# First condition block kept in fp32: its gate logits, token-major transposes and hi/lo split rescheduled, and one shared-weight low part moved to GpSimd

A Trainium2 kernel in raw Bass, reviewed for correctness before it was run.

## The reference

~~~python
import numpy as np
import jax
import jax.numpy as jnp
def _softmax(x, axis=-1):
    return jax.nn.softmax(x, axis=axis)
def _gelu(x):
    return jax.nn.gelu(x, approximate=True)
def _silu(x):
    return jax.nn.silu(x)
def _sigmoid(x):
    return jax.nn.sigmoid(x)
def _layernorm(x, axis=-1, eps=1e-05):
    m = jnp.mean(x, axis=axis, keepdims=True)
    v = jnp.var(x, axis=axis, keepdims=True)
    return (x - m) / jnp.sqrt(v + eps)
def _scatter_add(tgt, idx, src, axis=0):
    return tgt.at[idx].add(src)
def _segment_sum(src, seg, n):
    return jax.ops.segment_sum(src, seg, n)
kernel_name = 'mk_adaln_ffn_d1_seqx_r8_6b32dc'
def setup_inputs(seed: int=0):
    np.random.seed(seed)
    _w = jnp.asarray
    def _rec_inputs():
        import jax
        import jax.numpy as jnp
        _rk = jax.random.key(seed)
        x = -0.000125 + 0.9999 * jax.random.normal(jax.random.fold_in(_rk, 1), (4, 256, 256), jnp.float32)
        _lenS = 256 - jax.random.randint(jax.random.fold_in(_rk, 7), (4,), 0, max(1, 256 // 4) + 1, jnp.int32)
        _lenS2 = 256 - jax.random.randint(jax.random.fold_in(_rk, 8), (4,), 0, max(1, 256 // 4) + 1, jnp.int32)
        itok_B_0_15 = jax.random.randint(jax.random.fold_in(_rk, 11), (4,), 0, 16, jnp.int32)
        return (x, itok_B_0_15)
    x, itok_B_0_15 = _rec_inputs()
    def _L0_cond_setup():
        import jax, jax.numpy as jnp
        import numpy as np
        key = jax.random.key(seed)
        k1, k2, k3, k4 = jax.random.split(key, 4)
        B, S, IN, OUT, E = (64, 32, 256, 256, 16)
        bound = 1.0 / np.sqrt(IN)
        x = jax.random.normal(k1, (B, S, IN), dtype=jnp.float32)
        idx = jax.random.randint(k2, (B,), 0, E, dtype=jnp.int64)
        W = jax.random.uniform(k3, (E, IN, OUT), dtype=jnp.float32, minval=-bound, maxval=bound)
        b = jnp.full((E, OUT), 0.1, dtype=jnp.float32)
        return {'x': x, 'id': idx, 'W': W, 'b': b}
    _L0_cond_all = _L0_cond_setup()
    _L0_cond_in = {k: v for k, v in _L0_cond_all.items() if k in ('W', 'b')}
    del _L0_cond_all
    def _L0_ffn_setup():
        import jax, jax.numpy as jnp
        import numpy as np
        D = 256
        F = 176
        E = 8
        TOPK = 2
        N_SHARED = 2
        ROUTE_SCALE = 1.0
        def _swiglu(x, w1, w2, w3):
            return jax.nn.silu(x @ w1) * (x @ w3) @ w2
        key = jax.random.key(seed)
        ks = jax.random.split(key, 8)
        s = 0.02
        x = jax.random.normal(ks[0], (2, 128, D), dtype=jnp.float32)
        gate_w = jax.random.normal(ks[1], (D, E), dtype=jnp.float32) * s
        Fs = F * N_SHARED
        sw1 = jax.random.normal(ks[2], (D, Fs), dtype=jnp.float32) * s
        sw2 = jax.random.normal(ks[3], (Fs, D), dtype=jnp.float32) * s
        sw3 = jax.random.normal(ks[4], (D, Fs), dtype=jnp.float32) * s
        rw1 = jax.random.normal(ks[5], (E, D, F), dtype=jnp.float32) * s
        rw2 = jax.random.normal(ks[6], (E, F, D), dtype=jnp.float32) * s
        rw3 = jax.random.normal(ks[7], (E, D, F), dtype=jnp.float32) * s
        return {'x': x, 'gate_w': gate_w, 'sw1': sw1, 'sw2': sw2, 'sw3': sw3, 'rw1': rw1, 'rw2': rw2, 'rw3': rw3}
    _L0_ffn_all = _L0_ffn_setup()
    _L0_ffn_in = {k: v for k, v in _L0_ffn_all.items() if k in ('gate_w', 'sw1', 'sw2', 'sw3', 'rw1', 'rw2', 'rw3')}
    del _L0_ffn_all
    return {'x': x, 'itok_B_0_15': itok_B_0_15, 'L0_cond_W': _L0_cond_in['W'], 'L0_cond_b': _L0_cond_in['b'], 'L0_ffn_gate_w': _L0_ffn_in['gate_w'], 'L0_ffn_sw1': _L0_ffn_in['sw1'], 'L0_ffn_sw2': _L0_ffn_in['sw2'], 'L0_ffn_sw3': _L0_ffn_in['sw3'], 'L0_ffn_rw1': _L0_ffn_in['rw1'], 'L0_ffn_rw2': _L0_ffn_in['rw2'], 'L0_ffn_rw3': _L0_ffn_in['rw3']}
def reference(x, itok_B_0_15, L0_cond_W, L0_cond_b, L0_ffn_gate_w, L0_ffn_sw1, L0_ffn_sw2, L0_ffn_sw3, L0_ffn_rw1, L0_ffn_rw2, L0_ffn_rw3):
    import jax
    import jax.numpy as jnp
    def _L0_cond_ref(x, id, W, b):
        import jax, jax.numpy as jnp
        import numpy as np
        Wg = W[id]
        bg = b[id]
        out = jnp.einsum('bsi,bio->bso', x, Wg) + bg[:, None, :]
        return out
    def _L0_ffn_ref(x, gate_w, sw1, sw2, sw3, rw1, rw2, rw3):
        import jax, jax.numpy as jnp
        import numpy as np
        D = 256
        F = 176
        E = 8
        TOPK = 2
        N_SHARED = 2
        ROUTE_SCALE = 1.0
        def _swiglu(x, w1, w2, w3):
            return jax.nn.silu(x @ w1) * (x @ w3) @ w2
        B, T, _ = x.shape
        xf = x.reshape(-1, D)
        N = xf.shape[0]
        y = _swiglu(xf, sw1, sw2, sw3)
        scores = jax.nn.softmax(xf @ gate_w, axis=-1)
        weights, indices = jax.lax.top_k(scores, TOPK)
        weights = weights * ROUTE_SCALE
        cw = jnp.zeros((N, E), dtype=xf.dtype).at[jnp.arange(N)[:, None], indices].add(weights)
        for e in range(E):
            h = _swiglu(xf, rw1[e], rw2[e], rw3[e])
            y = y + cw[:, e:e + 1] * h
        return y.reshape(B, T, D)
    x = x + _L0_ffn_ref(_L0_cond_ref(x, itok_B_0_15, L0_cond_W, L0_cond_b), L0_ffn_gate_w, L0_ffn_sw1, L0_ffn_sw2, L0_ffn_sw3, L0_ffn_rw1, L0_ffn_rw2, L0_ffn_rw3)
    return x
_drawn_inputs = setup_inputs
def setup_inputs(seed=0):
    import zlib
    import numpy as np
    out = dict(_drawn_inputs(seed))
    spreads = {'L0_cond_b': (0.10000000149011612, 0.6)}
    factors = {'L0_cond_W': 8.0,
     'L0_ffn_gate_w': 8.0,
     'L0_ffn_sw1': 8.0,
     'L0_ffn_sw2': 8.0,
     'L0_ffn_sw3': 8.0,
     'L0_ffn_rw1': 8.0,
     'L0_ffn_rw2': 8.0,
     'L0_ffn_rw3': 8.0}
    for name, (base, spread) in spreads.items():
        noise = np.random.default_rng([zlib.crc32(name.encode()), seed]).standard_normal(out[name].shape)
        drawn = base * np.exp(spread * noise) if base else spread * noise
        out[name] = jnp.asarray(drawn.astype(out[name].dtype))
    for name, factor in factors.items():
        out[name] = (out[name] * factor).astype(out[name].dtype)
    return out
~~~

## The kernel before

This version passed the check below.

Parts that the change does not touch are left out, as marked.

~~~python
from contextlib import ExitStack
import concourse.bass as bass
from concourse import mybir
F32 = mybir.dt.float32
F32R = mybir.dt.float32r
BF16 = mybir.dt.bfloat16
I32 = mybir.dt.int32
U32 = mybir.dt.uint32
FP16 = mybir.dt.float16
ALU = mybir.AluOpType
ACT = mybir.ActivationFunctionType
AX = mybir.AxisListType
P = 128
WARM_BEFORE_X = 13
WARM_BEFORE_CONDITION = 3
WARM_BEFORE_ROWS = 6
def adaln_moe_ffn(nc, x, ids, cond_w, cond_b, gate_w, sw1, sw2, sw3, rw1, rw2, rw3, out):
    B, S, D = x.shape
    E, _, F = rw1.shape
    FS = sw1.shape[1]
    KD = D // P
    TOK = B * S
    JS = S // P
    NT = TOK // P
    TOPK = 2
    HALVES = 2
    HT = TOK // HALVES
    BH = B // HALVES
    M0 = FS % P
    NSH = -(-FS // P)
    FH = F // 2
    F2 = 2 * F
    NE = cond_b.shape[0]
    NTILE = (TOPK * TOK + E * (P - 1)) // P
    PAD = TOPK * TOK
    FIRST_SPLIT = 5
    FIRST_DOWN = 11
    HI13, LO13, ROW = 0, KD * F2, 2 * KD * F2
    ROOM = TOK + P
    PER_WORD = 8
    NWORD = -(-NTILE // PER_WORD)
    assert KD == 2 and JS == 2 and HT == 512 and BH == 2 and NSH == 3 and E == 8 and NT == 8 and FH <= P
    NBH = 8
    NBY = 4
    GW = P + 2 * E
    rows_dram = nc.dram_tensor("rows_by_expert", [E * ROOM, D], F32, kind="Internal").ap()
    y_dram = nc.dram_tensor("expert_out_by_choice_and_token", [TOPK * TOK, D], F32, kind="Internal").ap()
    with ExitStack() as ctx:
        def sb(name, shape, dt=F32):
            return ctx.enter_context(nc.sbuf_tensor(name, shape, dt))
        def sem(name):
            return ctx.enter_context(nc.semaphore(name))
# ... lines 53 to 82 left out
        gT_hi = [sb(f"gT_hi{i}", [FH, 2 * P], F32R) for i in range(2)]
        gT_lo = [sb(f"gT_lo{i}", [FH, 2 * P], F32R) for i in range(2)]
        raw2_rows = raw2[:, :, :, :].rearrange("p e c d -> p e (c d)")
        gT_f32 = [sb(f"gT_f32_{i}", [FH, 2 * P]) for i in range(2)]
        sh_raw = sb("sh_raw", [P, 2 * KD, FS])
        sh_area = sb("sh_area", [P, E * 2 * D], F32R)
        sh_hi, sh_lo = [sh_area[:, n * 2 * KD * FS:(n + 1) * 2 * KD * FS].rearrange("p (k f) -> p k f", k=2 * KD)
                        for n in range(2)]
        w2_lo = sh_area[0:FH, :].rearrange("p (e c) -> p e c", e=E)
        gate_raw = sb("gate_raw", [P, KD, E])
        turn_and_gate = sb("turn_and_gate", [P, P + 2 * GW], F32R)
        ids_bc = sb("ids_bc", [NE, B], ids.dtype)
        expert_no = sb("expert_no", [NE, 1], I32)
        one_hot = sb("one_hot", [NE, B])
        biasT = sb("biasT", [P, KD, B])
        ident = sb("ident", [P, P])
        before = sb("before", [P, P], BF16)
        tile_no = sb("tile_no", [P, NWORD * PER_WORD], I32)
        choice_and_token = sb("choice_and_token", [P, TOPK * NT], I32)
# ... lines 102 to 130 left out
        expd = sb("expd", [P, NT, E + TOPK])
        exp_sum = sb("exp_sum", [P, NT])
        exp_inv = sb("exp_inv", [P, NT])
        weight = sb("weight", [P, NT, TOPK])
        bank = [ctx.enter_context(nc.psum_tensor(f"bank{i}", [P, 512], F32)) for i in range(8)]
        xT_ps = [bank[4], bank[5], bank[6], bank[7]]
        h_ps = [[bank[KD * b + m][:, 0:S] for m in range(KD)] for b in range(B)]
        bias_ps = bank[7]
        htok_ps = bank
        rank_ps = bank[0][:, 0:72].rearrange("p (t e) -> p t e", e=E)
        table_ps = bank[0][:, 72:72 + NTILE]
        scratch = bank[1]
        expert_ps = scratch[:, 0:E]
        tiles_ps = scratch[:, 16:16 + E + 1].bitcast(I32)
        tiles_to = scratch[:, 32:32 + E + 1]
        shift_step = scratch[0:1, 48:48 + E - 1]
        experts_past = scratch[0:1, 64:64 + NWORD * PER_WORD]
        start_sum = scratch[0:1, 96:96 + NWORD * PER_WORD]
        start_row = scratch[0:1, 128:128 + NWORD * PER_WORD]
        hsT_ps = [bank[4][:, 0:256], bank[5][:, 0:256]]
        gT_ps = [bank[0][0:FH, 0:256], bank[2][0:FH, 0:256]]
        up_ps = [bank[6][:, 0:F2], bank[7][:, 0:F2]]
# ... lines 153 to 170 left out
        out_stored = sem("out_stored")
        ident_ready = sem("ident_ready")
        consts_ready = sem("consts_ready")
        expert_no_ready = sem("expert_no_ready")
        dve_consts_ready = sem("dve_consts_ready")
        one_hot_ready = sem("one_hot_ready")
        xT_ready = sem("xT_ready")
        xT_f32_ready = [sem(f"xT_f32_ready{b}") for b in range(B)]
        bias_ps_ready = sem("bias_ps_ready")
        biasT_ready = sem("biasT_ready")
        h_ready = sem("h_ready")
        hT_hi_ready = sem("hT_hi_ready")
        hT_lo_ready = sem("hT_lo_ready")
        gate_hi_ready = sem("gate_hi_ready")
        gate_lo_ready = sem("gate_lo_ready")
        sh_hi_ready = sem("sh_hi_ready")
        sh_lo_pool = sem("sh_lo_pool")
        sh_lo_dve = sem("sh_lo_dve")
        htok_ready = sem("htok_ready")
        h_sb_ready = sem("h_sb_ready")
        logit_ready = sem("logit_ready")
        routing = sem("routing")
        both_ready = sem("both_ready")
# ... lines 194 to 239 left out
        def shared_rows(c):
            return M0 if c == 0 else P
        def shared_cols(c):
            return slice(FS - M0, FS) if c == 0 else slice((c - 1) * P, c * P)
        groups = [(c, h) for c in range(NSH) for h in range(HALVES)]
# ... lines 245 to 296 left out
        def _(pool):
            nc.gpsimd.memset(ident[:, :], 0.0).then_inc(ident_ready, 1)
            pool.dma_start(ids_bc[:, :], ids.to_broadcast([NE, B])).then_inc(ids_in, 16)
            nc.gpsimd.iota(expert_no[:, :], pattern=[[0, 1]], base=0, channel_multiplier=1).then_inc(expert_no_ready, 1)
            pool.wait_ge(ident_ready, 1)
            nc.gpsimd.affine_select(out=ident[:, :], in_=ident[:, :], compare_op=ALU.not_equal, fill=1.0,
                                    base=0, pattern=[[-1, P]], channel_multiplier=1).then_inc(ident_ready, 1)
            condition_in(pool, nc.gpsimd, 2)
            pool.wait_ge(ident_ready, 2)
            nc.gpsimd.tensor_copy(turn_and_gate[:, 0:P], ident[:, :])
            nc.gpsimd.tensor_copy(turn_and_gate[:, P + GW + 2 * E:], ident[:, :])
            nc.gpsimd.memset(turn_and_gate[:, GW:GW + P].bitcast(F32), 0.0).then_inc(ident_ready, 1)
            nc.gpsimd.memset(before[:, :], 1.0).then_inc(consts_ready, 1)
            nc.gpsimd.iota(row_int, pattern=[[1, P]], base=0, channel_multiplier=0).then_inc(consts_ready, 1)
            nc.gpsimd.iota(base_int[:, :], pattern=[[0, 2 * JS], [ROOM, E]], base=P, channel_multiplier=0) \
                .then_inc(consts_ready, 1)
            nc.gpsimd.iota(room_start[:, :], pattern=[[ROOM, E]], base=0, channel_multiplier=0)
            nc.gpsimd.iota(tile_no[:, :], pattern=[[1, NWORD * PER_WORD]], base=1, channel_multiplier=0)
            nc.gpsimd.iota(choice_and_token[:, :], pattern=[[TOK, TOPK], [S, B], [1, JS]], base=-PAD,
                           channel_multiplier=JS)
            pool.wait_ge(consts_ready, 3)
            nc.gpsimd.tensor_copy(row_no[:, :], row_int)
            nc.gpsimd.tensor_copy(base_row[:, :], base_int[:, :])
            nc.gpsimd.affine_select(out=before[:, :], in_=before[:, :], compare_op=ALU.is_gt, fill=0.0,
                                    base=0, pattern=[[1, P]], channel_multiplier=-1).then_inc(consts_ready, 1)
            def dispatch(b):
                pool.wait_ge(h_sb_ready, JS * (b + 1))
                pool.wait_ge(slot_ready, min(b, BH) + 1)
                for t in range(JS * b, JS * b + JS):
                    for i in range(TOPK):
                        nc.gpsimd.indirect_dma_start(
                            out=rows_dram, out_offset=bass.IndirectOffsetOnAxis(ap=slot[:, i, t:t + 1], axis=0),
                            in_=h_sb[:, t, :], in_offset=None).then_inc(dispatched, 16)
            dispatch(0)
            pool.wait_ge(sh_hi_ready, 1)
            nc.gpsimd.tensor_tensor(sh_lo[:, :, shared_cols(0)], sh_raw[:, :, shared_cols(0)],
                                    sh_hi[:, :, shared_cols(0)].bitcast(F32), ALU.subtract).then_inc(sh_lo_pool, 1)
            for b in range(1, B):
                dispatch(b)
            def scatter(j):
                if j < FIRST_DOWN:
                    pool.wait_ge(y_sb_ready, j + 1)
                else:
                    pool.wait_ge(late_y_ready, j - FIRST_DOWN + 1)
                nc.gpsimd.indirect_dma_start(
                    out=y_dram, out_offset=bass.IndirectOffsetOnAxis(ap=dest[:, j:j + 1], axis=0),
                    in_=y_sb[j % NBY], in_offset=None, bounds_check=PAD - 1, oob_is_err=False) \
                    .then_inc(scattered[j % NBY], 16)
            pool.wait_ge(dest_ready, 1)
            for j in range(NTILE):
                scatter(j)
        @block.scalar
        def _(act):
            nc.scalar.preload_act_table(ACT.Exp)
            act.dma_start(x_sb[:, 0], x_tiled[0]).then_inc(x_in[0], 16)
            act.dma_start(x_sb[:, 1], x_tiled[1]).then_inc(x_in[1], 16)
            act.dma_start(gate_raw[:, :, :], gate_w.rearrange("(k p) e -> p k e", p=P)).then_inc(gate_in, 16)
            act.dma_start(bias_rows, cond_b).then_inc(bias_in, 16)
            condition_in(act, nc.scalar, 1)
            def xT_of(b):
                act.wait_ge(xT_ready, b + 1)
                nc.scalar.copy(xT_f32[b], xT_ps[b][:, :]).then_inc(xT_f32_ready[b], 1)
            def hT_hi_of(b, m):
                act.wait_ge(h_ready, KD * b + m + 1)
                if b == 0 and m == 0:
                    act.wait_ge(biasT_ready, 1)
                nc.scalar.activation(hT_hi[:, m, b * S:(b + 1) * S], h_ps[b][m], ACT.Identity,
                                     bias=biasT[:, m, b:b + 1]).then_inc(hT_hi_ready, 1)
            def sh_hi_of(c):
                cols = shared_cols(c)
                if c == 0:
                    act.wait_ge(sh_in, 16 * 2)
                nc.scalar.copy(sh_hi[:, :, cols], sh_raw[:, :, cols]).then_inc(sh_hi_ready, 1)
            def h_out_of(t):
                act.wait_ge(logit_ready, t + 1)
                nc.scalar.copy(h_sb[:, t, :].rearrange("p (k d) -> p k d", k=KD),
                               htok_ps[t][:, 0:KD * GW].rearrange("p (k d) -> p k d", k=KD)[:, :, 0:P]) \
                    .then_inc(h_sb_ready, 1)
            def shared_silu(g):
                c, h = groups[g]
                n = shared_rows(c)
                act.wait_ge(a_ready, g + 1)
                nc.scalar.activation(sil[0:n, c, h * HT:(h + 1) * HT], sh_a[g % 3][0:n, :], ACT.Silu) \
                    .then_inc(silu_ready, 1)
            xT_of(1)
            act.wait_ge(gate_in, 16)
            nc.scalar.copy(turn_and_gate[:, P:P + 2 * GW].rearrange("p (k c) -> p k c", k=KD)[:, :, 0:E],
                           gate_raw[:, :, :]).then_inc(gate_hi_ready, 1)
            hT_hi_of(0, 0)
            hT_hi_of(0, 1)
            xT_of(2)
            h_out_of(0)
            h_out_of(1)
            hT_hi_of(1, 0)
            hT_hi_of(1, 1)
            xT_of(3)
            hT_hi_of(2, 0)
            sh_hi_of(0)
            h_out_of(2)
            h_out_of(3)
            hT_hi_of(2, 1)
            hT_hi_of(3, 0)
            sh_hi_of(1)
            hT_hi_of(3, 1)
            sh_hi_of(2)
            for t in range(NT // 2, NT):
                h_out_of(t)
            act.wait_ge(shifted_ready, 1)
            nc.scalar.activation(expd[:, :, :], expd[:, :, :], ACT.Exp).then_inc(expd_ready, 1)
            nc.scalar.preload_act_table(ACT.Silu)
            def w13_hi_of(e):
                if e == 0:
                    act.wait_ge(raw13_in, 16 * 2 * KD * (E // 2))
                nc.scalar.copy(w_all[:, e, HI13:LO13], raw13_rows[:, e, :]).then_inc(w13_hi_ready, 1)
            for g in range(len(groups)):
                shared_silu(g)
# ... lines 413 to 418 left out
            def hsT_of(j):
                act.wait_ge(hsT_ps_ready, j + 1)
                nc.scalar.copy((hsT if j < FIRST_SPLIT else hsT_hi)[j % 2][:, :], hsT_ps[j % 2]).then_inc(hsT_ready, 1)
            def sil_of(j):
                act.wait_ge(up_ready, j + 1)
                nc.scalar.activation(gt[j % 2], up_ps[j % 2][:, 0:F], ACT.Silu).then_inc(sil_ready, 1)
            def gT_of(j):
                act.wait_ge(gT_ps_ready, j + 1)
                nc.scalar.copy((gT_f32 if j < FIRST_DOWN else gT_hi)[j % 2][:, :], gT_ps[j % 2]).then_inc(gT_ready, 1)
            def w2_hi_of(e):
                if e == 0:
                    act.wait_ge(raw2_in, 16 * 2)
                nc.scalar.copy(w2_hi[:, e, :], raw2_rows[:, e, :]).then_inc(w2_hi_ready, 1)
            def late_y_of(j):
                act.wait_ge(y_ps_ready, j + 1)
                act.wait_ge(scattered[j % NBY], 16 * (j // NBY))
                nc.scalar.copy(y_sb[j % NBY], y_ps[j % 2]).then_inc(late_y_ready, 1)
            hsT_of(0)
            for s in range(NTILE + 2):
# ... lines 438 to 447 left out
            for i in range(NBY):
                act.wait_ge(scattered[i], 16 * len(range(i, NTILE, NBY)))
            read_rows(act, 1)
        @block.vector
        def _(dve):
            for j in range(PER_WORD):
                nc.vector.memset(place_of[:, :, j:j + 1], float(E ** j))
            nc.vector.memset(both[:, NT, :], 0.0)
            nc.vector.memset(zeros[:, :], 0.0).then_inc(dve_consts_ready, 1)
            def lo_part(out_lo, value, hi):
                return nc.vector.tensor_tensor(out_lo, value, hi.bitcast(F32), ALU.subtract)
            def hT_lo_of(b, m):
                dve.wait_ge(hT_hi_ready, KD * b + m + 1)
                cols = slice(b * S, (b + 1) * S)
                nc.vector.scalar_tensor_tensor(
                    out=hT_lo[:, m, cols], in0=h_ps[b][m], scalar=biasT[:, m, b:b + 1],
                    in1=hT_hi[:, m, cols].bitcast(F32), op0=ALU.add, op1=ALU.subtract).then_inc(hT_lo_ready, 1)
            def shared_gate(g):
                c, h = groups[g]
                n = shared_rows(c)
                dve.wait_ge(silu_ready, g + 1)
                dve.wait_ge(b_ready, g + 1)
# ... lines 470 to 472 left out
            steps = {}
            def step(name, instruction):
                steps[name] = len(steps) + 1
                instruction.then_inc(routing, 1)
            def after(*names):
                dve.wait_ge(routing, max(steps[name] for name in names))
            def two_highest_of(b):
                these = range(JS * b, JS * b + JS)
                for t in these:
                    dve.wait_ge(htok_ready, t + 1)
                    nc.vector.tensor_reduce(logit[:, t, :],
                                            htok_ps[t][:, P:P + 2 * E].rearrange("p (w e) -> p e w", w=2),
                                            AX.X, ALU.add).then_inc(logit_ready, 1)
                for t in these:
                    dve.wait_ge(logit_ready, t + 1)
                    step(f"highest {t}", nc.vector.max(top8[:, t, :], logit[:, t, :]))
                for t in these:
                    after(f"highest {t}")
                    step(f"index {t}", nc.vector.max_index(index8[:, t, :], top8[:, t, :], logit[:, t, :]))
            dve.wait_ge(ids_in, 16)
            dve.wait_ge(expert_no_ready, 1)
            nc.vector.tensor_scalar(one_hot[:, :], ids_bc[:, :], expert_no[:, 0:1], None, ALU.is_equal) \
                .then_inc(one_hot_ready, 1)
            dve.wait_ge(xT_ready, 1)
            nc.vector.tensor_copy(xT_f32[0], xT_ps[0][:, :]).then_inc(xT_f32_ready[0], 1)
            dve.wait_ge(bias_ps_ready, 1)
            nc.vector.tensor_copy(biasT[:, :, :], bias_ps[:, 0:KD * B].rearrange("p (m b) -> p m b", b=B)) \
                .then_inc(biasT_ready, 1)
            dve.wait_ge(gate_hi_ready, 1)
            gates = turn_and_gate[:, P:P + 2 * GW].rearrange("p (k c) -> p k c", k=KD)
            lo_part(gates[:, :, E:2 * E], gate_raw[:, :, :], gates[:, :, 0:E]).then_inc(gate_lo_ready, 1)
            parts = (slice(0, JS), slice(JS, 2 * JS), slice(2 * JS, NT))
            def choose(part):
# ... lines 506 to 515 left out
                with nc.allow_low_precision(reason="zeros and ones"):
                    nc.vector.tensor_reduce(both[:, ts, :], chosen[:, :, ts, :].rearrange("p i t e -> p t e i"), AX.X,
                                            ALU.add).then_inc(both_ready, 1)
            def slots_of(part):
                ts = parts[part]
# ... lines 521 to 526 left out
                with nc.allow_low_precision(reason="whole numbers below 2^24"):
                    nc.vector.tensor_reduce(slot[:, :, ts], picked[:, :, ts, :], AX.X, ALU.add).then_inc(slot_ready, 1)
            def sh_lo_of(c):
                cols = shared_cols(c)
                dve.wait_ge(sh_hi_ready, c + 1)
                lo_part(sh_lo[:, :, cols], sh_raw[:, :, cols], sh_hi[:, :, cols]).then_inc(sh_lo_dve, 1)
            def at_row_of(first, last):
                for n in range(first, last):
                    ready = nc.vector.tensor_scalar(at_row[:, n, :], row_no[:, :], slot_row[:, n // NT, n % NT:n % NT + 1],
                                                    choice_and_token[:, n:n + 1], ALU.is_equal, ALU.mult)
                ready.then_inc(at_row_ready, 1)
            def w13_lo_of(e):
                dve.wait_ge(w13_hi_ready, e + 1)
                lo_part(w_all[:, e, LO13:ROW], raw13_rows[:, e, :], w_all[:, e, HI13:LO13]).then_inc(w13_lo_ready, 1)
            def base_of(b, j, ready):
                dve.wait_ge(acc_ready, ready)
                nc.vector.tensor_tensor(x_sb[:, b, j, :], y_acc[b][j], x_sb[:, b, j, :], ALU.add).then_inc(base_ready, 1)
            hT_lo_of(0, 0)
            hT_lo_of(0, 1)
            two_highest_of(0)
            dve.wait_ge(h_sb_ready, 2)
            dve.wait_ge(consts_ready, 4)
            dve.wait_ge(dve_consts_ready, 1)
            step("expert numbers", nc.vector.tensor_scalar(expert_ps, tile_no[:, 0:E], -1.0, None, ALU.add))
            step("no tile below the first expert", nc.vector.memset(tiles_ps[:, 0:1], 0))
            choose(0)
            hT_lo_of(1, 0)
            slots_of(0)
            hT_lo_of(1, 1)
            hT_lo_of(2, 0)
            two_highest_of(1)
            choose(1)
            hT_lo_of(2, 1)
            hT_lo_of(3, 0)
            slots_of(1)
            hT_lo_of(3, 1)
            two_highest_of(2)
            two_highest_of(3)
            choose(2)
            nc.vector.tensor_tensor(expd[:, :, 0:E], logit[:, :, :], top8[:, :, 0:1].to_broadcast([P, NT, E]), ALU.subtract)
            nc.vector.tensor_tensor(expd[:, :, E:], top8[:, :, 0:TOPK], top8[:, :, 0:1].to_broadcast([P, NT, TOPK]),
                                    ALU.subtract).then_inc(shifted_ready, 1)
            slots_of(2)
            step("rows rounded up", nc.vector.tensor_scalar(rounded_up[:, :], rank_ps[:, NT, :], float(P - 1), None,
# ... lines 571 to 599 left out
            with nc.allow_low_precision(reason="whole numbers below 2^24"):
                nc.vector.tensor_reduce(expert_words[:, :], word_parts[:, :, :], AX.X, ALU.add).then_inc(words_ready, 1)
            after("row of a tile")
            nc.vector.tensor_scalar(starts[:, :], start_row, shift[0:1, 0:1], last_start[0:1, E - 1:E],
                                    ALU.subtract, ALU.min).then_inc(starts_ready, 1)
            sh_lo_of(1)
            shared_gate(0)
            all_slots = [P, TOPK, NT, E]
            step("shift of the chosen", nc.vector.tensor_tensor(
                picked, chosen[:, :, :, :], shift[:, :].unsqueeze(1).unsqueeze(1).to_broadcast(all_slots), ALU.mult))
            after("shift of the chosen")
            step("shift of a slot", nc.vector.tensor_reduce(slot_shift[:, :, :], picked, AX.X, ALU.add))
            sh_lo_of(2)
            after("shift of a slot")
            dve.wait_ge(slot_ready, len(parts))
            step("slot by tiles", nc.vector.tensor_tensor(slot_tiled[:, :, :], slot_shift[:, :, :], slot[:, :, :], ALU.add))
            dve.wait_ge(expd_ready, 1)
            nc.vector.tensor_reduce(exp_sum[:, :], expd[:, :, 0:E], AX.X, ALU.add).then_inc(weighing, 1)
            after("slot by tiles")
            step("row", nc.vector.tensor_scalar(slot_row[:, :, :], slot_tiled[:, :, :], P - 1, None, ALU.bitwise_and))
            step("tile", nc.vector.tensor_scalar(slot_tile[:, :, :], slot_tiled[:, :, :], 7, None, ALU.logical_shift_right))
            dve.wait_ge(weighing, 1)
            nc.vector.reciprocal(exp_inv[:, :], exp_sum[:, :]).then_inc(weighing, 1)
# ... lines 623 to 644 left out
            dve.wait_ge(table_ready, 1)
            nc.vector.tensor_scalar(dest[:, :], table_ps, float(PAD), None, ALU.add).then_inc(dest_ready, 1)
            dve.wait_ge(filled, 16 * E)
            base_of(0, 0, 1)
# ... lines 649 to 657 left out
            def hsT_lo_of(j):
                dve.wait_ge(hsT_ready, j + 1)
                lo_part(hsT_lo[j % 2][:, :], hsT_ps[j % 2], hsT_hi[j % 2][:, :]).then_inc(hsT_lo_ready, 1)
            def gT_lo_of(j):
                dve.wait_ge(gT_ready, j + 1)
                lo_part(gT_lo[j % 2][:, :], gT_ps[j % 2], gT_hi[j % 2][:, :]).then_inc(gT_lo_ready, 1)
            def w2_lo_of(e):
                dve.wait_ge(w2_hi_ready, e + 1)
                lo_part(w2_lo[:, e, :], raw2_rows[:, e, :], w2_hi[:, e, :]).then_inc(w2_lo_ready, 1)
            def diagonals_of(t):
                for i in range(TOPK):
                    nc.vector.tensor_scalar(diagonal[t // JS - BH][i][:, :], ident[:, :], weight[:, t, i:i + 1],
                                            None, ALU.mult).then_inc(diagonal_ready, 1)
            for s in range(NTILE + 2):
                if FIRST_SPLIT <= s + 1 < NTILE:
# ... lines 673 to 687 left out
            x_row = x_sb[:, 1].rearrange("p j d -> p (j d)")
            nc.vector.tensor_tensor(x_row, bank[4][:, :], x_row, ALU.add).then_inc(base_ready, 1)
            def weigh(b, i, j):
                t = JS * b + j
                if i == 1:
                    dve.wait_ge(combining, min(t, JS * BH) + b // (B - 1) + 1)
                nc.vector.scalar_tensor_tensor(
                    out=x_sb[:, b, j, :], in0=y_tok[:, b, i, j * D:(j + 1) * D],
                    scalar=weight[:, t, i:i + 1], in1=x_sb[:, b, j, :],
                    op0=ALU.mult, op1=ALU.add).then_inc(combining if i == 0 else out_ready, 1)
            for b in range(BH):
                dve.wait_ge(y_in[b], 16 * TOPK)
# ... lines 700 to 705 left out
            for b in range(BH, B):
# ... lines 707 to 710 left out
                dve.wait_ge(weighed_ready, b - BH + 1)
                nc.vector.tensor_tensor(x_sb[:, b, 1, :], y_acc[b][1], x_sb[:, b, 1, :], ALU.add).then_inc(out_ready, 1)
        @block.tensor
        def _(pe):
# ... lines 715 to 718 left out
            def turn_x(b):
                pe.wait_ge(x_in[b], 16)
                for k in range(KD):
                    for j in range(JS):
                        last = nc.tensor.transpose(xT_ps[b][:, k * S + j * P:k * S + (j + 1) * P],
                                                   x_sb[:, b, j, k * P:(k + 1) * P], ident[:, :])
                last.then_inc(xT_ready, 1)
            def add_products(dst, operands, start, stop):
                for n, (w, v) in enumerate(operands):
                    last = nc.tensor.matmul(dst, w, v, start=start and n == 0, stop=stop and n == len(operands) - 1)
# ... lines 729 to 732 left out
            def condition(b, m):
                if m == 0:
                    pe.wait_ge(xT_f32_ready[b], 1)
                    pe.wait_ge(cw_in[b], 16)
                for k in range(KD):
                    last = nc.tensor.matmul(h_ps[b][m], cw_raw[:, b, k, m * P:(m + 1) * P],
                                            xT_f32[b][:, k * S:(k + 1) * S], start=(k == 0), stop=(k == KD - 1))
                last.then_inc(h_ready, 1)
            def h_by_token(b):
                pe.wait_ge(hT_hi_ready, KD * (b + 1))
                pe.wait_ge(hT_lo_ready, KD * (b + 1))
                if b == 0:
                    pe.wait_ge(ident_ready, 3)
                    pe.wait_ge(gate_lo_ready, 1)
                for t in range(JS * b, JS * b + JS):
                    cols = slice(t * P, (t + 1) * P)
                    both_halves = htok_ps[t][:, 0:GW + P]
                    second = htok_ps[t][:, P:GW + P]
                    nc.tensor.matmul(both_halves, hT_hi[:, 0, cols], turn_and_gate[:, 0:GW + P], start=True, stop=False)
                    nc.tensor.matmul(second, hT_hi[:, 1, cols], turn_and_gate[:, GW + P:], start=False, stop=False)
                    nc.tensor.matmul(second, hT_lo[:, 1, cols], turn_and_gate[:, GW + P:], start=False, stop=False)
                    nc.tensor.matmul(both_halves, hT_lo[:, 0, cols], turn_and_gate[:, 0:GW + P], start=False, stop=True) \
                        .then_inc(htok_ready, 1)
            def shared_up(g, w):
                c, h = groups[g]
                n = shared_rows(c)
                if w == 0:
                    if c == 0:
                        pe.wait_ge(sh_lo_pool, 1)
                    else:
                        pe.wait_ge(sh_lo_dve, c)
                if g < 3:
                    pe.wait_ge(h_sb_ready, 2 * g + 3 + w)
                elif w == 0:
                    pe.wait_ge(gated_ready, g - 2)
                toks = slice(h * HT, (h + 1) * HT)
                cols = shared_cols(c)
                three_passes((sh_a, sh_b)[w][g % 3][0:n, :],
                             [(sh_hi[:, KD * w + k, cols], sh_lo[:, KD * w + k, cols], hT_hi[:, k, toks], hT_lo[:, k, toks])
                              for k in range(KD)], True, True).then_inc((a_ready, b_ready)[w], 1)
            def shared_down(b, j):
                if b == 0 and j == 0:
                    pe.wait_ge(gated_ready, len(groups) - 1)
                    pe.wait_ge(sh2_in, 32)
                    pe.wait_ge(starts_ready, 1)
                toks = slice(b * S + j * P, b * S + (j + 1) * P)
                add_products(y_acc[b][j], [(gated[0:shared_rows(c), c, toks], sh2_raw[0:shared_rows(c), c, :])
                                           for c in range(NSH)], True, b < BH or j == 0).then_inc(acc_ready, 1)
            def ranks(part):
                ones = nc.const_aps.tensor(1.0, [P, P], BF16)
                first, last_tile = ((0, JS), (JS, 2 * JS), (2 * JS, NT))[part]
# ... lines 784 to 794 left out
                nc.tensor.matmul(rank_ps[:, first:last_tile, :], ones[0:1, :],
                                 base_row[:, 0:(last_tile - first) * E].rearrange("p (t e) -> p t e", e=E),
                                 start=False, stop=True).then_inc(rank_ps_ready, 1)
            def table():
                pe.wait_ge(at_tile_ready, 1)
                pe.wait_ge(at_row_ready, 4)
                for n in range(TOPK * NT):
                    last = nc.tensor.matmul(table_ps, at_row[:, n, :], at_tile[:, n, :], start=(n == 0),
                                            stop=(n == TOPK * NT - 1))
                last.then_inc(table_ready, 1)
            keep_warm(WARM_BEFORE_X)
            pe.wait_ge(ident_ready, 2)
            turn_x(0)
            keep_warm(WARM_BEFORE_CONDITION)
            turn_x(1)
            pe.wait_ge(one_hot_ready, 1)
            pe.wait_ge(bias_in, 16)
            for m in range(KD):
                last = nc.tensor.matmul(bias_ps[:, m * B:(m + 1) * B], bias_rows[:, m * P:(m + 1) * P], one_hot[:, :],
                                        start=True, stop=True)
            last.then_inc(bias_ps_ready, 1)
            condition(0, 0)
            condition(0, 1)
            turn_x(2)
            h_by_token(0)
            condition(1, 0)
            condition(1, 1)
            ranks(0)
            pe.wait_ge(biasT_ready, 1)
            turn_x(3)
            condition(2, 0)
            h_by_token(1)
            condition(2, 1)
            condition(3, 0)
            ranks(1)
            condition(3, 1)
            h_by_token(2)
            h_by_token(3)
            shared_up(0, 0)
# ... lines 834 to 841 left out
            def turn_rows(j):
# ... lines 843 to 845 left out
                for k in range(KD):
                    last = nc.tensor.transpose(hsT_ps[j % 2][:, k * P:(k + 1) * P], hs[j % NBH][:, k * P:(k + 1) * P],
                                               ident[:, :])
                last.then_inc(hsT_ps_ready, 1)
            def expert_of(j):
                return (words[j // PER_WORD] >> (3 * (j % PER_WORD))) & (E - 1)
            def up(j):
                e = expert_of(j)
                if j >= FIRST_SPLIT:
# ... lines 855 to 858 left out
                    for k in range(KD):
# ... lines 860 to 862 left out
                        products += [(hsT_hi[j % 2][:, rows], hi), (hsT_lo[j % 2][:, rows], hi),
                                     (hsT_hi[j % 2][:, rows], lo)]
                    add_products(up_ps[j % 2], products, True, True).then_inc(up_ready, 1)
                    return
                pe.wait_ge(hsT_ready, j + 1)
# ... lines 868 to 870 left out
                products = [(hsT[j % 2][:, k * P:(k + 1) * P],
                             raw13[:, bass.ds(e, 1), k, :, :].rearrange("p e w f -> p (e w f)")) for k in range(KD)]
                add_products(up_ps[j % 2], products, True, True).then_inc(up_ready, 1)
            def turn_gated(j):
                pe.wait_ge(gt_ready, j + 1)
                if j == 0:
                    pe.wait_ge(dest_ready, 1)
                for c in range(2):
                    last = nc.tensor.transpose(gT_ps[j % 2][:, c * P:(c + 1) * P], gt[j % 2][:, c * FH:(c + 1) * FH],
                                               ident[:, :])
                last.then_inc(gT_ps_ready, 1)
            def down(j):
                e = expert_of(j)
# ... lines 884 to 887 left out
                if j >= FIRST_DOWN:
# ... lines 889 to 892 left out
                    for c in range(2):
# ... lines 894 to 896 left out
                        products += [(gT_hi[j % 2][:, rows], hi), (gT_lo[j % 2][:, rows], hi),
                                     (gT_hi[j % 2][:, rows], lo)]
                    add_products(y_ps[j % 2], products, True, True).then_inc(y_ps_ready, 1)
                    return
                pe.wait_ge(gT_ready, j + 1)
# ... lines 902 to 904 left out
                products = [(gT_f32[j % 2][:, c * P:(c + 1) * P],
                             raw2[:, bass.ds(e, 1), c, :].rearrange("p e d -> p (e d)")) for c in range(2)]
                add_products(y_ps[j % 2], products, True, True).then_inc(y_ps_ready, 1)
            shared_down(0, 0)
            turn_rows(0)
# ... lines 910 to 930 left out
            for b in range(BH, B):
                pe.wait_ge(y_in[b], 16 * TOPK)
                add_products(y_acc[b][1], [(diagonal[b - BH][i][:, :], y_tok[:, b, i, D:2 * D]) for i in range(TOPK)],
                             False, True).then_inc(weighed_ready, 1)
_INS = ['x', 'itok_B_0_15', 'L0_cond_W', 'L0_cond_b', 'L0_ffn_gate_w', 'L0_ffn_sw1', 'L0_ffn_sw2', 'L0_ffn_sw3',
        'L0_ffn_rw1', 'L0_ffn_rw2', 'L0_ffn_rw3']
def kernel(**inputs):
# ... lines 938 to 943 left out
    for name in _INS:
# ... lines 945 to 948 left out
        args.append(nc.dram_tensor(f"in_{name}_dram", a.shape, _mybir.dt.from_np(a.dtype), kind="ExternalInput").ap())
    x = arrays["in_x_dram"]
    out = nc.dram_tensor("out_dram", x.shape, _mybir.dt.from_np(x.dtype), kind="ExternalOutput").ap()
# ... lines 952 to 955 left out
~~~

## The change

The change shortens the path from the first conditioned rows to the first routing decision. The first batch's h is written once in fp32 to `first_h`, half by ScalarE and half by VectorE. TensorE then computes its gate logits straight from that buffer into a bank of their own and turns h to token order with plain transposes, so ScalarE can copy the rows out without waiting for the logit reduction. The hi/lo split of that batch, needed only by the shared experts, moves to a later gap, and the low part of shared column group 2 moves from VectorE to GpSimd.

~~~diff
--- before.py
+++ after.py
@@ -88,8 +88,9 @@
         sh_area = sb("sh_area", [P, E * 2 * D], F32R)
         sh_hi, sh_lo = [sh_area[:, n * 2 * KD * FS:(n + 1) * 2 * KD * FS].rearrange("p (k f) -> p k f", k=2 * KD)
                         for n in range(2)]
         w2_lo = sh_area[0:FH, :].rearrange("p (e c) -> p e c", e=E)
+        first_h = sb("first_h", [P, KD, S])
         gate_raw = sb("gate_raw", [P, KD, E])
         turn_and_gate = sb("turn_and_gate", [P, P + 2 * GW], F32R)
         ids_bc = sb("ids_bc", [NE, B], ids.dtype)
         expert_no = sb("expert_no", [NE, 1], I32)
@@ -136,8 +137,9 @@
         xT_ps = [bank[4], bank[5], bank[6], bank[7]]
         h_ps = [[bank[KD * b + m][:, 0:S] for m in range(KD)] for b in range(B)]
         bias_ps = bank[7]
         htok_ps = bank
+        first_gate_ps = bank[4]
         rank_ps = bank[0][:, 0:72].rearrange("p (t e) -> p t e", e=E)
         table_ps = bank[0][:, 72:72 + NTILE]
         scratch = bank[1]
         expert_ps = scratch[:, 0:E]
@@ -178,8 +180,13 @@
         xT_f32_ready = [sem(f"xT_f32_ready{b}") for b in range(B)]
         bias_ps_ready = sem("bias_ps_ready")
         biasT_ready = sem("biasT_ready")
         h_ready = sem("h_ready")
+        first_h_act = sem("first_h_act")
+        first_h_dve = sem("first_h_dve")
+        first_gate_ready = sem("first_gate_ready")
+        first_hi_ready = sem("first_hi_ready")
+        first_lo_ready = sem("first_lo_ready")
         hT_hi_ready = sem("hT_hi_ready")
         hT_lo_ready = sem("hT_lo_ready")
         gate_hi_ready = sem("gate_hi_ready")
         gate_lo_ready = sem("gate_lo_ready")
@@ -326,14 +333,19 @@
                     for i in range(TOPK):
                         nc.gpsimd.indirect_dma_start(
                             out=rows_dram, out_offset=bass.IndirectOffsetOnAxis(ap=slot[:, i, t:t + 1], axis=0),
                             in_=h_sb[:, t, :], in_offset=None).then_inc(dispatched, 16)
+            def sh_lo_of(c):
+                cols = shared_cols(c)
+                pool.wait_ge(sh_hi_ready, c + 1)
+                nc.gpsimd.tensor_tensor(sh_lo[:, :, cols], sh_raw[:, :, cols], sh_hi[:, :, cols].bitcast(F32),
+                                        ALU.subtract).then_inc(sh_lo_pool, 1)
             dispatch(0)
-            pool.wait_ge(sh_hi_ready, 1)
-            nc.gpsimd.tensor_tensor(sh_lo[:, :, shared_cols(0)], sh_raw[:, :, shared_cols(0)],
-                                    sh_hi[:, :, shared_cols(0)].bitcast(F32), ALU.subtract).then_inc(sh_lo_pool, 1)
-            for b in range(1, B):
-                dispatch(b)
+            sh_lo_of(0)
+            dispatch(1)
+            dispatch(2)
+            sh_lo_of(2)
+            dispatch(3)
             def scatter(j):
                 if j < FIRST_DOWN:
                     pool.wait_ge(y_sb_ready, j + 1)
                 else:
@@ -357,19 +369,20 @@
                 act.wait_ge(xT_ready, b + 1)
                 nc.scalar.copy(xT_f32[b], xT_ps[b][:, :]).then_inc(xT_f32_ready[b], 1)
             def hT_hi_of(b, m):
                 act.wait_ge(h_ready, KD * b + m + 1)
-                if b == 0 and m == 0:
-                    act.wait_ge(biasT_ready, 1)
                 nc.scalar.activation(hT_hi[:, m, b * S:(b + 1) * S], h_ps[b][m], ACT.Identity,
                                      bias=biasT[:, m, b:b + 1]).then_inc(hT_hi_ready, 1)
             def sh_hi_of(c):
                 cols = shared_cols(c)
                 if c == 0:
                     act.wait_ge(sh_in, 16 * 2)
                 nc.scalar.copy(sh_hi[:, :, cols], sh_raw[:, :, cols]).then_inc(sh_hi_ready, 1)
             def h_out_of(t):
-                act.wait_ge(logit_ready, t + 1)
+                if t < JS:
+                    act.wait_ge(htok_ready, t + 1)
+                else:
+                    act.wait_ge(logit_ready, t + 1)
                 nc.scalar.copy(h_sb[:, t, :].rearrange("p (k d) -> p k d", k=KD),
                                htok_ps[t][:, 0:KD * GW].rearrange("p (k d) -> p k d", k=KD)[:, :, 0:P]) \
                     .then_inc(h_sb_ready, 1)
             def shared_silu(g):
@@ -381,10 +394,12 @@
             xT_of(1)
             act.wait_ge(gate_in, 16)
             nc.scalar.copy(turn_and_gate[:, P:P + 2 * GW].rearrange("p (k c) -> p k c", k=KD)[:, :, 0:E],
                            gate_raw[:, :, :]).then_inc(gate_hi_ready, 1)
-            hT_hi_of(0, 0)
-            hT_hi_of(0, 1)
+            act.wait_ge(h_ready, 1)
+            act.wait_ge(biasT_ready, 1)
+            nc.scalar.activation(first_h[:, 0, :], h_ps[0][0], ACT.Identity, bias=biasT[:, 0, 0:1]) \
+                .then_inc(first_h_act, 1)
             xT_of(2)
             h_out_of(0)
             h_out_of(1)
             hT_hi_of(1, 0)
@@ -394,8 +409,10 @@
             sh_hi_of(0)
             h_out_of(2)
             h_out_of(3)
             hT_hi_of(2, 1)
+            act.wait_ge(first_h_dve, 1)
+            nc.scalar.copy(hT_hi[:, :, 0:S], first_h[:, :, :]).then_inc(first_hi_ready, 1)
             hT_hi_of(3, 0)
             sh_hi_of(1)
             hT_hi_of(3, 1)
             sh_hi_of(2)
@@ -456,9 +473,9 @@
             nc.vector.memset(zeros[:, :], 0.0).then_inc(dve_consts_ready, 1)
             def lo_part(out_lo, value, hi):
                 return nc.vector.tensor_tensor(out_lo, value, hi.bitcast(F32), ALU.subtract)
             def hT_lo_of(b, m):
-                dve.wait_ge(hT_hi_ready, KD * b + m + 1)
+                dve.wait_ge(hT_hi_ready, KD * (b - 1) + m + 1)
                 cols = slice(b * S, (b + 1) * S)
                 nc.vector.scalar_tensor_tensor(
                     out=hT_lo[:, m, cols], in0=h_ps[b][m], scalar=biasT[:, m, b:b + 1],
                     in1=hT_hi[:, m, cols].bitcast(F32), op0=ALU.add, op1=ALU.subtract).then_inc(hT_lo_ready, 1)
@@ -478,11 +495,15 @@
                 dve.wait_ge(routing, max(steps[name] for name in names))
             def two_highest_of(b):
                 these = range(JS * b, JS * b + JS)
                 for t in these:
-                    dve.wait_ge(htok_ready, t + 1)
-                    nc.vector.tensor_reduce(logit[:, t, :],
-                                            htok_ps[t][:, P:P + 2 * E].rearrange("p (w e) -> p e w", w=2),
+                    if b == 0:
+                        dve.wait_ge(first_gate_ready, t + 1)
+                        both_parts = first_gate_ps[:, 2 * E * t:2 * E * t + 2 * E]
+                    else:
+                        dve.wait_ge(htok_ready, t + 1)
+                        both_parts = htok_ps[t][:, P:P + 2 * E]
+                    nc.vector.tensor_reduce(logit[:, t, :], both_parts.rearrange("p (w e) -> p e w", w=2),
                                             AX.X, ALU.add).then_inc(logit_ready, 1)
                 for t in these:
                     dve.wait_ge(logit_ready, t + 1)
                     step(f"highest {t}", nc.vector.max(top8[:, t, :], logit[:, t, :]))
@@ -540,10 +561,11 @@
                 lo_part(w_all[:, e, LO13:ROW], raw13_rows[:, e, :], w_all[:, e, HI13:LO13]).then_inc(w13_lo_ready, 1)
             def base_of(b, j, ready):
                 dve.wait_ge(acc_ready, ready)
                 nc.vector.tensor_tensor(x_sb[:, b, j, :], y_acc[b][j], x_sb[:, b, j, :], ALU.add).then_inc(base_ready, 1)
-            hT_lo_of(0, 0)
-            hT_lo_of(0, 1)
+            dve.wait_ge(h_ready, 2)
+            dve.wait_ge(biasT_ready, 1)
+            nc.vector.tensor_scalar(first_h[:, 1, :], h_ps[0][1], biasT[:, 1, 0:1], None, ALU.add).then_inc(first_h_dve, 1)
             two_highest_of(0)
             dve.wait_ge(h_sb_ready, 2)
             dve.wait_ge(consts_ready, 4)
             dve.wait_ge(dve_consts_ready, 1)
@@ -556,8 +578,10 @@
             hT_lo_of(2, 0)
             two_highest_of(1)
             choose(1)
             hT_lo_of(2, 1)
+            dve.wait_ge(first_hi_ready, 1)
+            lo_part(hT_lo[:, :, 0:S], first_h[:, :, :], hT_hi[:, :, 0:S]).then_inc(first_lo_ready, 1)
             hT_lo_of(3, 0)
             slots_of(1)
             hT_lo_of(3, 1)
             two_highest_of(2)
@@ -608,9 +632,8 @@
             step("shift of the chosen", nc.vector.tensor_tensor(
                 picked, chosen[:, :, :, :], shift[:, :].unsqueeze(1).unsqueeze(1).to_broadcast(all_slots), ALU.mult))
             after("shift of the chosen")
             step("shift of a slot", nc.vector.tensor_reduce(slot_shift[:, :, :], picked, AX.X, ALU.add))
-            sh_lo_of(2)
             after("shift of a slot")
             dve.wait_ge(slot_ready, len(parts))
             step("slot by tiles", nc.vector.tensor_tensor(slot_tiled[:, :, :], slot_shift[:, :, :], slot[:, :, :], ALU.add))
             dve.wait_ge(expd_ready, 1)
@@ -738,13 +761,10 @@
                     last = nc.tensor.matmul(h_ps[b][m], cw_raw[:, b, k, m * P:(m + 1) * P],
                                             xT_f32[b][:, k * S:(k + 1) * S], start=(k == 0), stop=(k == KD - 1))
                 last.then_inc(h_ready, 1)
             def h_by_token(b):
-                pe.wait_ge(hT_hi_ready, KD * (b + 1))
-                pe.wait_ge(hT_lo_ready, KD * (b + 1))
-                if b == 0:
-                    pe.wait_ge(ident_ready, 3)
-                    pe.wait_ge(gate_lo_ready, 1)
+                pe.wait_ge(hT_hi_ready, KD * b)
+                pe.wait_ge(hT_lo_ready, KD * b)
                 for t in range(JS * b, JS * b + JS):
                     cols = slice(t * P, (t + 1) * P)
                     both_halves = htok_ps[t][:, 0:GW + P]
                     second = htok_ps[t][:, P:GW + P]
@@ -752,20 +772,37 @@
                     nc.tensor.matmul(second, hT_hi[:, 1, cols], turn_and_gate[:, GW + P:], start=False, stop=False)
                     nc.tensor.matmul(second, hT_lo[:, 1, cols], turn_and_gate[:, GW + P:], start=False, stop=False)
                     nc.tensor.matmul(both_halves, hT_lo[:, 0, cols], turn_and_gate[:, 0:GW + P], start=False, stop=True) \
                         .then_inc(htok_ready, 1)
+            def first_h_by_token():
+                pe.wait_ge(first_h_act, 1)
+                pe.wait_ge(first_h_dve, 1)
+                pe.wait_ge(ident_ready, 3)
+                pe.wait_ge(gate_lo_ready, 1)
+                for t in range(JS):
+                    add_products(first_gate_ps[:, 2 * E * t:2 * E * t + 2 * E],
+                                 [(first_h[:, k, t * P:(t + 1) * P],
+                                   turn_and_gate[:, P + k * GW:P + k * GW + 2 * E].bitcast(F32)) for k in range(KD)],
+                                 True, True).then_inc(first_gate_ready, 1)
+                for t in range(JS):
+                    for k in range(KD):
+                        last = nc.tensor.transpose(htok_ps[t][:, k * GW:k * GW + P], first_h[:, k, t * P:(t + 1) * P],
+                                                   ident[:, :])
+                    last.then_inc(htok_ready, 1)
             def shared_up(g, w):
                 c, h = groups[g]
                 n = shared_rows(c)
                 if w == 0:
-                    if c == 0:
-                        pe.wait_ge(sh_lo_pool, 1)
+                    if c == 1:
+                        pe.wait_ge(sh_lo_dve, 1)
                     else:
-                        pe.wait_ge(sh_lo_dve, c)
+                        pe.wait_ge(sh_lo_pool, c // 2 + 1)
                 if g < 3:
                     pe.wait_ge(h_sb_ready, 2 * g + 3 + w)
                 elif w == 0:
                     pe.wait_ge(gated_ready, g - 2)
+                if g == 0 and w == 0:
+                    pe.wait_ge(first_lo_ready, 1)
                 toks = slice(h * HT, (h + 1) * HT)
                 cols = shared_cols(c)
                 three_passes((sh_a, sh_b)[w][g % 3][0:n, :],
                              [(sh_hi[:, KD * w + k, cols], sh_lo[:, KD * w + k, cols], hT_hi[:, k, toks], hT_lo[:, k, toks])
@@ -815,12 +852,12 @@
             last.then_inc(bias_ps_ready, 1)
             condition(0, 0)
             condition(0, 1)
             turn_x(2)
-            h_by_token(0)
+            first_h_by_token()
             condition(1, 0)
+            ranks(0)
             condition(1, 1)
-            ranks(0)
             pe.wait_ge(biasT_ready, 1)
             turn_x(3)
             condition(2, 0)
             h_by_token(1)
~~~

## The check

The check is the build for the chip, then a run in the instruction-level simulator with its race detector on. The run must end, and the outputs must be finite and agree with the reference within bounds. The ways it can end:

A. it passes
B. a data race: two accesses to the same memory (SBUF, PSUM or DRAM) that nothing orders, a PSUM bank conflict among them
C. a semaphore race: a wait that different increments can meet, or an increment or clear that is not ordered with a wait and can change what the wait sees
D. deadlock or hang: instructions wait on each other for ever, whether the build finds the cycle, the simulator stops, or the run times out
E. NaN or inf turns up in an output or on the way
F. wrong values: finite, but they differ from the reference by more than the check allows
G. a read of memory that was never written or still holds another tile's data, or an access out of bounds
H. the build refuses the kernel: no space, an operand or instruction that the hardware rules do not allow, or a check of the builder such as low-precision accumulation
I. the chip stops the program with an error

## The review, before the run

**PSUM bank 4, the new `first_gate_ps`.** This place deserves the least trust.
- Both token tiles share `bank[4]`: t=0 uses columns 0:16 and t=1 uses columns 16:32.
- PE increments after each tile with `True, True).then_inc(first_gate_ready, 1)`.
- VectorE waits `dve.wait_ge(first_gate_ready, t + 1)`. At value 1 it may start its `tensor_reduce` over columns 0:16.
- PE does not wait before issuing the two t=1 matmuls into columns 16:32 of the same bank and the same partitions. Nothing orders that write against the VectorE read.
- VectorE has only the short `first_h` addition before this wait, so it is likely parked there when the increment lands. The t=1 matmuls are right behind.
- The bytes are disjoint, but the Trainium skill's page "PSUM — Partial Sum Buffer" says two engines on one bank and quadrant collide even at different columns. It says to guard by bank.

The older code respects this. `turn_x`, the bias matmuls and `table` increment once, after the last write to their bank. The old `h_out_of` waited on `logit_ready`, which kept ScalarE and VectorE from reading one bank together. A wait for 2 before the first reduction would close the gap.

**Bank 4 before and after.** The old contents, `xT_ps[0]`, are read by VectorE, and `condition(0,0)` has already waited on `xT_f32_ready[0]`. The next writer is `condition(2,0)`. It follows `ranks(0)`, whose input from `choose(0)` comes after both logit reductions. This holds provided the hidden `ranks` lines wait on `both_ready`.

**Banks 0 and 1.** The transposes wait for `first_h_act` and `first_h_dve`, so both h reads are over. ScalarE reads bank 0 while PE writes bank 1. VectorE's scratch writes in bank 1 come after `dve.wait_ge(h_sb_ready, 2)`. `ranks(0)` into bank 0 is behind the same wait.

**`first_h`.**
- ScalarE later rereads the half it wrote. The order is `first_h_act`, then PE, then `htok_ready`, then the wait in `h_out_of(0)`.
- VectorE rereads its own half through `first_h_dve` and `first_hi_ready`.
- PE's later use of the hi/lo split made from it, in `shared_up`, waits `first_lo_ready`.

**Counts.**
- `hT_hi_ready` and `hT_lo_ready` now start at batch 1. The waits `KD * (b - 1) + m + 1` and `KD * b` match 6 increments each.
- `htok_ready` still reaches 8, and `logit_ready` reaches 8.
- `sh_lo_pool` becomes 1 for c=0 and 2 for c=2, matching `c // 2 + 1`. `sh_lo_dve` reaches 1.
- A hidden wait for 2 on `sh_lo_dve` would hang, but none is visible.

**Deadlock.**
- `ranks(0)` before `condition(1,1)` needs `h_out_of(0)` and `h_out_of(1)`, which need only `turn_x(2)` and the transposes. Both come earlier on PE.
- GpSimd's `sh_lo_of(2)` follows `dispatch(2)`, which needs the third `slot_ready`. VectorE issues that before `sh_lo_of(1)`, so the c=1 and c=2 matmuls do not wait in a circle.

**Layouts and dtypes.**
- Gate columns start at 128 and 272, 16 wide, hi then lo. `P + k * GW` with GW=144 gives exactly these.
- Transposes land at 0:128 and 144:272, which `h_out_of` reads.
- Both matmul operands are fp32 after `bitcast(F32)`.
- The second `start=True` clears written bits over the bank but leaves the finished data of t=0.

**Numerics.** First-batch logits use fp32 products and the transposes replace a split sum, so accuracy should not drop.

**Space.** `first_h` adds 2 KiB per partition and there are five more semaphores. The full allocation is not visible.

**`sh_area` reuse.** GpSimd's write of c=2 reaches VectorE's later `w2_lo` writes through `sh_lo_pool`, PE, ScalarE and `shared_gate`.

Chances: A 27%, B 62%, C 1%, D 3%, E 1%, F 2%, G 1%, H 3%, I 0%.

Forecast: B

## The result

The version failed with a data race.

~~~text
PsumBankConflict: PSUM bank conflict (core 0): DVE READ(bank4) and the earlier PE WRITE(bank4) both use PSUM bank 4, partitions 0-31, and nothing orders them: the earlier instruction is PE instruction #38 and engine DVE is only synchronized with PE instructions through #36. Two engines may not access one 2048-byte PSUM bank within the same 32-partition quadrant at the same time, reads included and whether or not their bytes overlap (here partitions 0-127 on PE and 0-127 on DVE): the bank is one single-ported RAM per partition and the hardware does not arbitrate. On trn2 the NEFF runs to completion and NRT reports TRAINIUM_NC_ERROR_TYPE_PSUM_COLLISION (NRT_EXEC_COMPLETED_WITH_ERR, code 1004), a colliding read can return corrupted data and a colliding Activation or DVE write is mostly dropped; measured for every pairing of a PE write, an Activation read or write and a DVE read or write in one block, clean across quadrants and across banks. Order the two with a semaphore wait, or put them on different banks. (neuron-cc's scheduler fences such pairs, in a pass concourse does not run; Tile serializes the accesses to each PSUM bank.)
Prior Instruction I-1419 :  PE Matmult out=[dt.float32@bank4_set+16:[[512, 128], [1, 16]]] in=[dt.float32@turn_and_gate_set+272:[[416, 128], [1, 16]], dt.float32@first_h_set+384:[[512, 128], [1, 128]]] start_tensor_calc=False stop_tensor_calc=True tile_size=(128, 128) tile_position=(0, 0)  update:S[first_gate_ready]++1
Current Instruction I-983 : DVE TensorReduce wait:S[first_gate_ready]>=1 out=[dt.float32@logit_set:[[64, 128], [1, 8]]] in=[dt.float32@bank4_set:[[512, 128], [1, 8], [8, 2]]] op=AluOpType.add axis=AxisListType.X  update:S[logit_ready]++1
~~~

## The repair

A later version passed the same check. Against the failing version:

~~~diff
--- before.py
+++ after.py
@@ -489,27 +489,29 @@
                                         ALU.mult).then_inc(gated_ready, 1)
             steps = {}
             def step(name, instruction):
                 steps[name] = len(steps) + 1
                 instruction.then_inc(routing, 1)
             def after(*names):
                 dve.wait_ge(routing, max(steps[name] for name in names))
             def two_highest_of(b):
                 these = range(JS * b, JS * b + JS)
-                for t in these:
-                    if b == 0:
-                        dve.wait_ge(first_gate_ready, t + 1)
-                        both_parts = first_gate_ps[:, 2 * E * t:2 * E * t + 2 * E]
-                    else:
+                if b == 0:
+                    dve.wait_ge(first_gate_ready, 1)
+                    nc.vector.tensor_reduce(logit[:, 0:JS, :],
+                                            first_gate_ps[:, 0:JS * 2 * E].rearrange("p (t w e) -> p t e w", t=JS, w=2),
+                                            AX.X, ALU.add).then_inc(logit_ready, JS)
+                else:
+                    for t in these:
                         dve.wait_ge(htok_ready, t + 1)
-                        both_parts = htok_ps[t][:, P:P + 2 * E]
-                    nc.vector.tensor_reduce(logit[:, t, :], both_parts.rearrange("p (w e) -> p e w", w=2),
-                                            AX.X, ALU.add).then_inc(logit_ready, 1)
+                        nc.vector.tensor_reduce(logit[:, t, :],
+                                                htok_ps[t][:, P:P + 2 * E].rearrange("p (w e) -> p e w", w=2),
+                                                AX.X, ALU.add).then_inc(logit_ready, 1)
                 for t in these:
                     dve.wait_ge(logit_ready, t + 1)
                     step(f"highest {t}", nc.vector.max(top8[:, t, :], logit[:, t, :]))
                 for t in these:
                     after(f"highest {t}")
                     step(f"index {t}", nc.vector.max_index(index8[:, t, :], top8[:, t, :], logit[:, t, :]))
             dve.wait_ge(ids_in, 16)
             dve.wait_ge(expert_no_ready, 1)
             nc.vector.tensor_scalar(one_hot[:, :], ids_bc[:, :], expert_no[:, 0:1], None, ALU.is_equal) \
@@ -773,22 +775,23 @@
                     nc.tensor.matmul(second, hT_lo[:, 1, cols], turn_and_gate[:, GW + P:], start=False, stop=False)
                     nc.tensor.matmul(both_halves, hT_lo[:, 0, cols], turn_and_gate[:, 0:GW + P], start=False, stop=True) \
                         .then_inc(htok_ready, 1)
             def first_h_by_token():
                 pe.wait_ge(first_h_act, 1)
                 pe.wait_ge(first_h_dve, 1)
                 pe.wait_ge(ident_ready, 3)
                 pe.wait_ge(gate_lo_ready, 1)
                 for t in range(JS):
-                    add_products(first_gate_ps[:, 2 * E * t:2 * E * t + 2 * E],
-                                 [(first_h[:, k, t * P:(t + 1) * P],
-                                   turn_and_gate[:, P + k * GW:P + k * GW + 2 * E].bitcast(F32)) for k in range(KD)],
-                                 True, True).then_inc(first_gate_ready, 1)
+                    last = add_products(first_gate_ps[:, 2 * E * t:2 * E * t + 2 * E],
+                                        [(first_h[:, k, t * P:(t + 1) * P],
+                                          turn_and_gate[:, P + k * GW:P + k * GW + 2 * E].bitcast(F32)) for k in range(KD)],
+                                        True, True)
+                last.then_inc(first_gate_ready, 1)
                 for t in range(JS):
                     for k in range(KD):
                         last = nc.tensor.transpose(htok_ps[t][:, k * GW:k * GW + P], first_h[:, k, t * P:(t + 1) * P],
                                                    ident[:, :])
                     last.then_inc(htok_ready, 1)
             def shared_up(g, w):
                 c, h = groups[g]
                 n = shared_rows(c)
                 if w == 0:
~~~

## Which parts matter

Each of these was run through the same check:

- only the part of the repair at lines 782 to 785 (from `add_products(first_gate_ps[:, 2 * E * t:2 * E * t + 2 * E],`) of the failing version: deadlocked ("DeadlockException: Deadlock detected! / simulate(): machine quiescent with 22 timeline(s) still parked — deadlock: /   core 0 I-128: parked on SemWait { wait: SyncWait { sync_type: semaphore, id: 171, ant_name: Some("starts_ready"), wait_mode: sem_ge_imm, wait_value: Some(1), wait_reg: None }, receive_overhead_ns: 0 }")

## Why

**The fault.** `first_gate_ps = bank[4]` puts the gate logits of both token tiles of batch 0 into one PSUM bank. In `first_h_by_token`, the slice `first_gate_ps[:, 2 * E * t:2 * E * t + 2 * E]` is columns 0:16 for t=0 and 16:32 for t=1. Each covers all 128 partitions, so both tiles share all four quadrants of the bank.

The line `True, True).then_inc(first_gate_ready, 1)` sits inside the loop over t, so TensorE signals after each tile. VectorE waits with `dve.wait_ge(first_gate_ready, t + 1)`. Its t=0 reduction is therefore released at value 1, after the first tile's second matmul. TensorE goes straight on to the two t=1 matmuls with no wait between them. Nothing orders those writes against the reduction.

**How the message follows.**
- The VectorE instruction waits for `S[first_gate_ready]>=1`, reads bank 4 from offset 0 and writes `logit_set` from offset 0. That is t=0.
- The TensorE instruction writes `bank4_set+16` from `first_h_set+384` and `turn_and_gate_set+272`. With k=1 and t=1 these are 256+128=384 in `first_h` and 128+144=272 in `turn_and_gate`, and it carries the second increment. It is the last t=1 matmul.
- The message calls it #38 and says VectorE is synchronized only through #36. With two matmuls per tile, #36 fits the t=0 matmul that made the first increment.

The bytes are disjoint, but the rule is per bank and quadrant. The old code could signal per tile because `htok_ps = bank` gave each token tile a bank of its own. The change moved two tiles into one bank and kept the per-tile signal.

**What removes it.** On TensorE, the repair binds the result of `add_products` to `last` and calls `last.then_inc(first_gate_ready, 1)` once, after the loop. TensorE runs its matmuls in order, so value 1 now means every write of both tiles to bank 4 is done. On VectorE, a single wait for 1 precedes a single reduction over both tiles. This is a true ordering of the two accesses, not a silencing of the checker.

The two sides must change together. With only the TensorE lines, the run deadlocked. The semaphore then reaches 1 and no more, while VectorE's t=1 trip still waits for 2. That wait in `two_highest_of(0)` comes before the rest of VectorE's routing work, including the much later instruction that increments `starts_ready`. The printed message shows a timeline parked on `starts_ready`, which fits a VectorE stream that never got that far. The message does not name the VectorE wait itself, so that link is read from the code.

The VectorE part alone was not run. By the code it would read columns 16:32 after the t=0 signal only, so it would not fix the race.

Fusing the two reductions is not what orders the bank. The increment by `JS` keeps `logit_ready` at 2 after batch 0, so the later waits on `t + 1` still count correctly. The `else` branch keeps the old per-tile code. A smaller repair would leave TensorE alone and make VectorE wait for `JS` before its first batch-0 reduction; that is not run.

The evidence does not settle whether the two accesses overlapped in time, only that nothing ordered them. It also does not say why #38 is reported and not #37.

## On a chip

Yes, it could do harm on a chip whenever the second tile's matmuls overlap the first reduction. The Trainium skill's page "PSUM — Partial Sum Buffer" reports that such a pair raises `PSUM_COLLISION` with status 1004 even at disjoint columns, and that colliding reads mostly return wrong data, here the gate logits of the first token tile. No run on a chip is shown, so how often the two would overlap is open.

## The review in hindsight

The review was right on the letter, the place and the mechanism. The deciding step was to set the signal against the bank and not against the bytes: "At value 1 it may start its `tensor_reduce` over columns 0:16", followed by "PE does not wait before issuing the two t=1 matmuls into columns 16:32 of the same bank". It then refused to take disjoint columns as a defence. The tool named the same pair of instructions.

The comparison with `turn_x`, the bias matmuls and `table`, which signal once after the last write of their group to its bank, showed which convention the new code had left.

The remark that VectorE "is likely parked there" was not needed: the message rests on the missing order, not on timing. The proposed cure, a wait for 2 before the first reduction, agrees with the code but was not run; the repair that passed signals once from TensorE and waits for 1.

## What to carry to other kernels

When results that had a PSUM bank each are packed into one bank, check the signalling as well as the columns: a signal per slice can let a reader start while TensorE still writes the next slice of the same bank and quadrant. Check that the first reader waits for the last of those writes, through one signal after it or the full count, or that TensorE waits for the reader before it writes the next slice, and that the bank's next writer waits for the readers. Change the number of increments and the wait values together; here the producer's half of the repair alone turned the race into a deadlock.
